# A change to a kernel

A Trainium2 kernel in raw Bass. Each change is traced through the code before it is run; then its result is given, and at the end why.

## The inputs

From the reference program:

~~~python
kernel_name = 'mk_metaformer_d4_conv_nhwc256_r4_f9f41d'
~~~

The reference program's inputs, by name, type and shape:

~~~text
x: float32 [2, 16, 16, 64]
L0_conv_in_proj_w: float32 [64, 256]
L0_conv_conv_w: float32 [128, 128, 3, 3]
L0_conv_conv_b: float32 [128]
L0_conv_xproj_w: float32 [192, 128]
L0_conv_dt_w: float32 [4, 128, 16]
L0_conv_dt_b: float32 [4, 128]
L0_conv_A_logs: float32 [4, 128, 16]
L0_conv_Ds: float32 [4, 128]
L0_conv_out_proj_w: float32 [128, 64]
L0_ffn_Wr: float32 [64, 8]
L0_ffn_br: float32 [8]
L0_ffn_ln_g: float32 [8, 64]
L0_ffn_ln_b: float32 [8, 64]
L0_ffn_W1: float32 [8, 64, 256]
L0_ffn_b1: float32 [8, 256]
L0_ffn_W2: float32 [8, 256, 64]
L0_ffn_b2: float32 [8, 64]
L1_conv_qkv_w: float32 [192, 64]
L1_conv_qkv_b: float32 [192]
L1_conv_proj_w: float32 [64, 64]
L1_conv_proj_b: float32 [64]
L1_conv_rpb: float32 [8, 13, 13]
L1_ffn_Wg: float32 [64, 8]
L1_ffn_bg: float32 [8]
L1_ffn_W1: float32 [8, 64, 256]
L1_ffn_b1: float32 [8, 256]
L1_ffn_W2: float32 [8, 256, 64]
L1_ffn_b2: float32 [8, 64]
L2_conv_W1: float32 [64, 16]
L2_conv_b1: float32 [16]
L2_conv_W2: float32 [16, 36]
L2_conv_b2: float32 [36]
L2_ffn_gate_w: float32 [64, 8]
L2_ffn_gate_b: float32 [8]
L2_ffn_w1: float32 [8, 64, 256]
L2_ffn_b1: float32 [8, 256]
L2_ffn_w2: float32 [8, 256, 64]
L2_ffn_b2: float32 [8, 64]
L3_conv_W: float32 [64, 64]
L3_ffn_gate_w: float32 [64, 16]
L3_ffn_gate_b: float32 [16]
L3_ffn_w1: float32 [16, 64, 128]
L3_ffn_w2: float32 [16, 64, 128]
L3_ffn_w3: float32 [16, 128, 64]
~~~

## The kernel

This version passes the check below. Parts that the changes do not touch are left out, as marked.

~~~python
from contextlib import ExitStack
import concourse.bass as bass
from concourse import mybir
import numpy as np
ALU = mybir.AluOpType
ACT = mybir.ActivationFunctionType
F32 = mybir.dt.float32
BF16 = mybir.dt.bfloat16
X_AXIS = mybir.AxisListType.X
P = 128
BATCH, SIDE, CH = 2, 16, 64
TOKENS = BATCH * SIDE * SIDE
# ... lines 13 to 15 left out
IMAGES, HALF, TPI = BATCH, TOKENS // BATCH, TOKENS // BATCH // P
# ... lines 17 to 22 left out
SEQ = SIDE * SIDE
PAIRS_PER_DIR = GROUPS * PER_GROUP // 2
# ... lines 25 to 27 left out
HEADS, HEAD_CH, WIN = 8, 8, 7
KEY_ROWS = 11
KEYS = KEY_ROWS * SIDE
KEY_HALF = KEYS // 2
KEY_ROW0 = [0, 5]
HEAD_SCALE = float(HEAD_CH) ** -0.5
UNITS = TB * HEADS
HEAD_PAIRS = HEADS // 2
TAPS, INV_GROUPS, INV_HID = 9, 4, 16
# ... lines 37 to 41 left out
NORMS = [(n, im) for n in range(1, 6) for im in range(IMAGES)] + [(6, 0), (7, 0), (6, 1), (7, 1)]
# ... lines 43 to 52 left out
TURNS = [turn for both in COPIED_AT for turn in both]
BC_AT = [PAIRS_PER_DIR * k + ii for k in range(DIRS - 1) for ii in (3, 5)]
def image_of(i):
    return (i - WHOLE) // UNITS_PER_IMAGE if i >= WHOLE else None
# ... lines 57 to 67 stand in the diff
    ctx = ExitStack()
    with ctx:
        def sb(name, shape, dt=F32):
            return ctx.enter_context(nc.sbuf_tensor(name, shape, dt))
        def sem(name):
            return ctx.enter_context(nc.semaphore(name))
        ps = ctx.enter_context(nc.psum_tensor("ps", [P, 8, BANK], F32))
        def bank(i):
            return ps[:, i, :]
# ... lines 77 to 84 left out
        def turn_bank(n, im):
            if n == 0:
                return bank(im)
            if (n, im) == (1, 0):
                return bank(7)
            if (n, im) == (1, 1):
                return bank(6)
            if (n, im) in ((4, 1), (5, 0)):
                return bank(7)
            if (n, im) == (7, 0):
                return bank(3)
            return bank(0)
# ... lines 97 to 102 left out
        def four_bank(im, q, t=0):
# ... lines 104 to 106 left out
        def img(v, im):
            return v[:, HALF * im:HALF * im + HALF]
        def of_image(im):
            return range(TPI * im, TPI * im + TPI)
        def norm_no(n, im):
            return NORMS.index((n, im)) + 1 if n else 0
# ... lines 113 to 128 left out
        def col(name, i=0):
            o = COLS_AT[name][0] + i
            return cols[:, o:o + 1]
        def colv(name):
            o, n = COLS_AT[name]
            return cols[:, o:o + n]
# ... lines 135 to 139 left out
        xt = sb("xt", [P, TOKENS])
# ... lines 141 to 148 left out
        aexp = sb("aexp", [P, 64])
        aneg = sb("aneg", [P, 64])
        w_out = sb("w_out", [P, CH])
        idle = sb("idle", [P, 512], BF16)
# ... lines 153 to 158 stand in the diff
        w_i1 = sb("w_i1", [P, INV_HID])
        w_i2 = sb("w_i2", [P, 5, P])
        w_pt = sb("w_pt", [P, CH])
        arena = sb("arena", [P, ARENA])
# ... lines 163 to 181 left out
        hid = view(0, 16 * HALF).rearrange("p (r l) -> p r l", l=HALF)
        yb = view(4096, 8 * HALF).rearrange("p (q l) -> p q l", l=HALF)
# ... lines 184 to 190 left out
        qf = view(0, 1024).rearrange("p (a l) -> p a l", a=2)
        kf = view(1024, 1024).rearrange("p (a l) -> p a l", a=2)
        sm = view(5120, 16 * KEYS).rearrange("p (r k) -> p r k", r=16)
        pr = view(7936, 16 * KEYS).rearrange("p (r k) -> p r k", r=16)
# ... lines 195 to 210 left out
        mx = sb("mx", [P, UNITS]); nmx = sb("nmx", [P, UNITS]); rsum = sb("rsum", [P, UNITS]); rrec = sb("rrec", [P, UNITS])
        load = {n: sem("l_" + n) for n in LOADS}
        dve_step, pool_step = sem("dve_step"), sem("pool_step")
        spread_var, unscale_ready, half_ready = sem("spread_var"), sem("unscale_ready"), sem("half_ready")
        var_ready, rstd_ready, ln_ready = sem("var_ready"), sem("rstd_ready"), sem("ln_ready")
        xt_padded, w_i2_padded = sem("xt_padded"), sem("w_i2_padded")
        xt_ps, resid = [sem("xt_ps_0"), sem("xt_ps_1")], sem("resid")
        xt_sb = [sem("xt_sb_act"), sem("xt_sb_dve")]
        zeroed = sem("zeroed")
        prep_ps, fdt_ps, aexp_ready, aneg_ready = sem("prep_ps"), sem("fdt_ps"), sem("aexp_ready"), sem("aneg_ready")
        fdt_sb, bias_seen, w1_scaled = sem("fdt_sb"), sem("bias_seen"), sem("w1_scaled")
        xi_ps, z_ps, xp_ready, conv_ps, u0_ready = sem("xi_ps"), sem("z_ps"), sem("xp_ready"), sem("conv_ps"), sem("u0_ready")
        zs_ready = sem("zs_ready")
        rev_ps, u_ready, dts_ps, delta_ready = sem("rev_ps"), sem("u_ready"), sem("dts_ps"), sem("delta_ready")
        delta_u_ready = [sem(f"delta_u_{k}") for k in range(DIRS)]
        u_back_ready = sem("u_back_ready")
        b1f_ready, hc_last = sem("b1f_ready"), sem("hc_last")
        bc_ps, bc_sb, diag_ready = sem("bc_ps"), sem("bc_sb"), sem("diag_ready")
        first_cols_zero, bias_half = sem("first_cols_zero"), sem("bias_half")
        dspread, uspread, exp_done = sem("dspread"), sem("uspread"), sem("exp_done")
        mul_done, scan_done, hc_done, sum_done = sem("mul_done"), sem("scan_done"), sem("hc_done"), sem("sum_done")
        gated_ready, proj_ps = sem("gated_ready"), sem("proj_ps")
        logits, gap, gap_act, count_read = (sem(n) for n in ("logits", "gap", "gap_act", "count_read"))
        hid_ps, hid_ready, y_ready, y_turned, comb = (sem(n) for n in ("hid_ps", "hid_ready", "y_ready", "y_turned", "comb"))
        yb_act, yb_dve = sem("yb_act"), sem("yb_dve")
        acc_ready, gate_ready, last_four = sem("acc_ready"), sem("gate_ready"), sem("last_four")
        logits_read = sem("logits_read")
        oh_ready, count_ps = sem("oh_ready"), sem("count_ps")
# ... lines 239 to 246 stand in the diff
        def high(v2d):
            return v2d.bitcast(BF16).rearrange("p (l two) -> p l two", two=2)[:, :, 1]
        def tiles(v, n=TB):
            return v.rearrange("p (t e) -> p t e", t=n)
        def spread_last(v, n):
            return v.unsqueeze(2).to_broadcast([v.shape[0], v.shape[1], n])
        def probs_copy(eng, u):
            eng.wait_ge(pt_ps, u + 1)
# ... lines 255 to 262 stand in the diff
        def segments(v):
            return v.rearrange("p s (j l) -> p (s j) l", l=SEQ)
        def states_of(i):
            h = states[i % STATE_SLOTS]
# ... lines 267 to 270 left out
        def token_row(i, v):
# ... lines 272 to 274 left out
            return img(bc[:, k, v], image_of(i)).unsqueeze(1).to_broadcast([P, 4, SEQ])
# ... lines 276 to 281 left out
        def delta_u(eng, k):
            if k == 2:
                eng.wait_ge(u_ready, 1)
            elif k:
                eng.wait_ge(u_back_ready, 1 + k // 2)
            eng.wait_ge(delta_ready, k + 1)
            eng.tensor_tensor(dd[:, k, 1], dd[:, k, 0], u[:, k], ALU.mult).then_inc(delta_u_ready[k], 1)
# ... lines 289 to 292 left out
        def _(sp):
            def get(name, dst, src):
                sp.dma_start(dst, src).then_inc(load[name], 16)
# ... lines 296 to 313 left out
            get("rpb", bias[:], d["rpb"])
# ... lines 315 to 326 left out
            for im in range(IMAGES):
                sp.wait_ge(resid, len(NORMS) + 1 + im)
# ... lines 329 to 332 left out
        def _(pool):
            def norm_scale(n, im):
                tt = slice(TPI * im, TPI * im + TPI)
                pool.wait_ge(var_ready, norm_no(n, im) + 1)
                pool.tensor_tensor(rstd[:, 0, tt], ve[:, 0, tt], mhalf[:, 0, tt], ALU.pow).then_inc(rstd_ready, 1)
# ... lines 338 to 343 left out
            pool.memset(xt[:], 0.0).then_inc(xt_padded, 1)
# ... lines 345 to 354 left out
            def times_b_on_pool(n):
# ... lines 356 to 361 left out
                pool.tensor_tensor(states_of(j), inputs, token_row(j, 0), ALU.mult).then_inc(pool_mul, 1)
            delta_u(pool, 2)
            for i in range(PAIRS - HC_ON_DVE):
# ... lines 365 to 367 left out
                elif i % PAIRS_PER_DIR == 0:
# ... lines 369 to 371 left out
                if i == PAIRS - 3:
                    norm_scale(1, 0)
# ... lines 374 to 376 left out
                pool.tensor_tensor(hc_of(i), states_of(i), token_row(i, 1), ALU.mult).then_inc(hc_done, 1)
# ... lines 378 to 383 left out
            def last_quarter():
                i = PAIRS - 1
                pool.wait_ge(sum_done, (i - HC_SLOTS) // 2 + 1)
                pool.wait_ge(scan_done, PAIRS)
                pool.tensor_tensor(hc_of(i)[:, 3], states_of(i)[:, 3], img(bc[:, DIRS - 1, 1], 1), ALU.mult).then_inc(hc_done, 1)
            last_quarter()
            norm_scale(1, 1)
# ... lines 391 to 403 stand in the diff
            sums = [0]
            def summed(ins):
                sums[0] += 1
                ins.then_inc(acc_ready, 1)
# ... lines 408 to 414 left out
            norm_scale(7, 1)
# ... lines 416 to 441 left out
        def _(act):
            act.wait_ge(xt_padded, 1)
            def turned(n):
                m = P if n % 2 else CH
                act.wait_ge(xt_ps[0], n + 1)
                act.activation(xt[0:m, 0:HALF], turn_bank(n, 0)[0:m, 0:HALF], ACT.Copy).then_inc(xt_sb[0], 1)
            act.preload_act_table(ACT.Exp)
            turned(0)
            act.wait_ge(prep_ps, 1)
            act.activation(aexp[:], bank(4)[:, 0:64], ACT.Exp).then_inc(aexp_ready, 1)
            act.wait_ge(aexp_ready, 1)
            act.activation(aneg[:], aexp[:], ACT.Copy, scale=-1.0).then_inc(aneg_ready, 1)
            act.preload_act_table(ACT.Silu)
# ... lines 455 to 460 stand in the diff
            for k in range(DIRS):
                act.wait_ge(dts_ps, k + 1)
                act.activation(dd[:, k, 0], bank(k), ACT.Softplus, bias=col("dt_b", k)).then_inc(delta_ready, 1)
            act.preload_act_table(ACT.Exp)
            def bc_copy(q):
                act.wait_ge(bc_ps, q + 1)
                act.activation(bc[:, q // 2, q % 2], bank(7), ACT.Copy).then_inc(bc_sb, 1)
            def input_copy(turn):
# ... lines 469 to 472 left out
                act.activation(copied[n % 2][:, s], bank(7), ACT.Copy).then_inc(copied_sb, 1)
            def decays(i):
# ... lines 475 to 477 left out
                if i >= WHOLE:
                    for s in range(2):
                        act.wait_ge(dspread, tiles_done(i) + 3 + s)
                        for j in range(2):
# ... lines 482 to 484 left out
                            act.activation(a, a, ACT.Exp, scale=aneg[:, q:q + 1]).then_inc(exp_done, 1)
                    return
                for s, (g, m) in enumerate(pair_tiles[i]):
# ... lines 488 to 490 left out
                    act.activation(a, a, ACT.Exp, scale=aneg[:, q:q + 1]).then_inc(exp_done, 1)
            decays(0)
            bc_copy(1)
            for i in range(1, PAIRS):
                k, ii = divmod(i, PAIRS_PER_DIR)
                decays(i)
                if i == 1:
                    act.wait_ge(rev_ps, 1)
                    act.activation(u[:, 1], bank(7), ACT.Copy).then_inc(u_back_ready, 1)
                if i == 2:
                    act.wait_ge(u_back_ready, 1)
                    act.activation(grid(u[:, 3]), columns_first(u[:, 1]), ACT.Copy).then_inc(u_back_ready, 1)
# ... lines 503 to 506 left out
                if i >= PAIRS - 4:
# ... lines 508 to 510 left out
                    act.activation(o, o, ACT.Copy, scale=col("ln_g", p)).then_inc(w1_scaled, 1)
            def attended(im):
                act.wait_ge(pv, HEAD_PAIRS * im + HEAD_PAIRS)
                act.activation(at[:, im], bank(7), ACT.Copy).then_inc(at_sb, 1)
            def experts(f, im, func):
                stage = IMAGES * f + im
                base = 16 * stage
                for j in range(16):
                    act.wait_ge(hid_ps, base + j + 1)
                    p, q = divmod(j, 4)
                    blk = 4 * p + 2 * (q % 2) + q // 2
                    b1 = b1f[:, blk:blk + 1] if f == 0 else col(f"b1_{f}", blk)
                    if stage == 2 and j == 4:
                        attended(1)
                    act.activation(hid[:, j], hid_bank(stage, j)[:, 0:HALF], func, bias=b1).then_inc(hid_ready, 1)
                    if j == (11 if stage == 0 else 5 if stage == 1 else 3):
                        second_gate(f, im)
                    if j == 7:
                        biased_output(f, im, 0)
                    if j == 11 and stage == 0:
                        biased_output(f, im, 1)
                    if j == 11 and im == 1:
                        turned(LN_OF_FFN[f] + 1)
                biased_output(f, im, 2)
                if im == 0:
                    biased_output(f, im, 3)
            def biased_output(f, im, p):
                act.wait_ge(y_ready, 4 * (IMAGES * f + im) + p + 1)
                act.activation(yb[:, p], bank(y_bank(IMAGES * f + im, p))[:, 0:HALF], ACT.Identity, bias=col(f"b2_{f}", p)).then_inc(yb_act, 1)
            def second_gate(f, im):
                act.wait_ge(gap, IMAGES * f + im + 1)
                if f != 2:
                    tt = slice(TPI * im, TPI * im + TPI)
                    act.activation(th[:, tt], m2[:, tt], ACT.Tanh, scale=-0.5).then_inc(gap_act, 1)
                else:
                    ee = slice(16 * im, 16 * im + 16)
                    act.activation(ex[:, ee], dl[:, ee], ACT.Exp).then_inc(gap_act, 1)
            turned(1)
            act.preload_act_table(ACT.Gelu)
            act.wait_ge(b1f_ready, 1)
# ... lines 551 to 556 stand in the diff
                    act.activation(img(kf[:, a], im), bank(7 if im else 4)[:, HALF * a:HALF * a + HALF], ACT.Identity,
                                   bias=col("k_b", a)).then_inc(k_sb, 1)
            keys(0)
            for v in range(IMAGES * HEAD_PAIRS):
# ... lines 561 to 563 left out
                for unit in range(4 * v, 4 * v + 4):
                    act.activation(pr[:, unit % 16], sm[:, unit % 16], ACT.Exp, bias=nmx[:, unit:unit + 1],
                                   accum_out=rsum[:, unit:unit + 1]).then_inc(prob, 1)
                if v == 1:
# ... lines 568 to 578 stand in the diff
            act.preload_act_table(ACT.Exp)
            act.wait_ge(zeroed, 4)
            def involution(im):
                act.wait_ge(xt_sb[im], 5)
                act.activation(xpp[0:CH, im, 1:SIDE + 1, 1:SIDE + 1], square_of(img(xt[0:CH], im)), ACT.Copy).then_inc(pad_ready, 1)
                act.wait_ge(ih_ps, im + 1)
                act.activation(img(ih, im)[0:INV_HID], bank(1)[0:INV_HID, 0:HALF], ACT.Identity,
                               bias=col("b_i1")[0:INV_HID]).then_inc(ih_sb, 1)
            involution(0)
            involution(1)
            turned(5)
            experts(2, 0, ACT.Relu)
            experts(2, 1, ACT.Relu)
            act.preload_act_table(ACT.Silu)
            turned(7)
            def output_copy(im, q):
                act.wait_ge(y_ready, 24 + 4 * im + q + 1)
                act.activation(yb[:, 2 * q:2 * q + 2], bank(5 + q % 2).rearrange("p (g l) -> p g l", g=2), ACT.Copy).then_inc(yb_act, 1)
# ... lines 597 to 611 left out
        def _(pe):
            def keep_warm(n, into=5):
                for _ in range(n):
                    pe.matmul(bank(into), idle[:, 0:P], idle[:], start=True, stop=True)
            def turn(n, im):
                m = P if n % 2 else CH
                for t in of_image(im):
                    pe.wait_ge(ln_ready, t + 1 if n == 0 else TPI * norm_no(n, im) + TPI + t % TPI + 1)
                    last = pe.transpose(turn_bank(n, im)[0:m, (t % TPI) * P:(t % TPI + 1) * P], xn[:, t, 0:m], ident)
                last.then_inc(xt_ps[im], 1)
            def turned(n, im):
                pe.wait_ge(xt_sb[im], n + 1)
# ... lines 624 to 627 left out
            keep_warm(11, 6)
# ... lines 629 to 639 left out
            for im in range(IMAGES):
                turned(0, im)
            pe.wait_ge(xt_padded, 1)
            pe.matmul(bank(1), w_in[:, 0:INNER], xt[:], start=True, stop=True).then_inc(xi_ps, 1)
            pe.matmul(bank(6), w_in[:, INNER:], xt[:], start=True, stop=True).then_inc(z_ps, 1)
# ... lines 645 to 677 left out
            def w1_block(f, blk):
                p, q = divmod(blk, 4)
                half, o = (q // 2, (2 * p + q % 2) * P) if f < 3 else (blk // 16, blk % 16 * P)
                return w1[f][CH * half:CH * half + CH, o:o + P]
            def bias_blocks(n):
# ... lines 683 to 686 left out
                half = n // 4
# ... lines 688 to 704 left out
            def spread_delta(i):
                if i >= WHOLE:
                    for j in range(2):
                        for s, (g, m) in enumerate(four_tiles[i][j]):
                            rows_ = slice(32 * g, 32 * g + 32)
                            src = img(dd[rows_, i // PAIRS_PER_DIR, 0], image_of(i))[:, 1:SEQ]
                            dst = decay_banks(i)[:, s, SEQ * j + 1:SEQ * j + SEQ]
                            pe.matmul(dst, spread[rows_, m], src, start=True, stop=True).then_inc(dspread, 1)
                    return
                for s, (g, m) in enumerate(pair_tiles[i]):
                    rows_ = slice(32 * g, 32 * g + 32)
                    src = dd[rows_, i // PAIRS_PER_DIR, 0].rearrange("p (b l) -> p b l", b=2)[:, :, 1:SEQ]
                    dst = decay_banks(i)[:, s].rearrange("p (b l) -> p b l", b=2)[:, :, 1:SEQ]
                    pe.matmul(dst, spread[rows_, m], src, start=True, stop=True).then_inc(dspread, 1)
# ... lines 719 to 743 left out
            def spread_to_copy(turn):
# ... lines 745 to 748 left out
                pe.wait_ge(bc_sb, 2 + sum(at < TURNS[turn] for at in BC_AT))
# ... lines 750 to 804 left out
            for i in range(PAIRS):
# ... lines 806 to 825 left out
                if k < DIRS - 1 and ii in (3, 5):
                    pe.wait_ge(copied_sb, sum(turn < i for turn in TURNS))
# ... lines 828 to 833 left out
            def logits_of(f, im):
                n = E_OF[f]
                for t in of_image(im):
                    last = pe.matmul(logits_bank(f, im)[:, (t % TPI) * n:(t % TPI + 1) * n], xt[:, t * P:(t + 1) * P], wr[f][:],
                                     start=True, stop=True)
                last.then_inc(logits, 1)
            def hidden(f, im, p):
                base = 16 * (IMAGES * f + im)
                for j in (4 * p, 4 * p + 2):
                    if j >= 4:
                        pe.wait_ge(hid_ready, base + j - 2)
                    elif base == 0 and j == 0:
                        pe.wait_ge(mul_done, products_by_dve(PAIRS - 1))
                    elif base == 0:
                        pe.wait_ge(scan_done, PAIRS - 1)
                    blk = 4 * p + (j % 4) // 2
                    pe.matmul(hid_bank(IMAGES * f + im, j)[:, 0:HALF], w1_block(f, blk), img(xt[0:CH], im), start=True, stop=True)\
                      .then_inc(hid_ps, 1)
                    pe.matmul(hid_bank(IMAGES * f + im, j + 1)[:, 0:HALF], w1_block(f, blk + 2), img(xt[CH:P], im), start=True, stop=True)\
                      .then_inc(hid_ps, 1)
            def down(f, im, p):
                stage = IMAGES * f + im
                base = 16 * stage
                if p == 2:
                    pe.wait_ge(yb_act, outputs_by_act(stage) + 1)
# ... lines 859 to 862 left out
                for q in range(4):
# ... lines 864 to 866 left out
                    last = pe.matmul(ps[o:o + CH, y_bank(stage, p), 0:HALF], w2[f][:, 4 * p + 2 * (q % 2) + q // 2], hid[:, j],
                                     start=(q < 2), stop=(q >= 2), skip_group_check=True)
                last.then_inc(y_ready, 1)
            def output_turn(f, im, p):
                stage = IMAGES * f + im
                if stage == 0:
                    pe.wait_ge(yb_act, p + 1)
                elif output_on_act(stage, p):
                    pe.wait_ge(yb_act, outputs_by_act(stage) + p // 2 + p % 2 + 1)
                else:
                    pe.wait_ge(yb_dve, outputs_by_dve(stage) + p // 2 + 1)
                if p == 0:
                    pe.wait_ge(logits_read, stage + 1)
                    if f == 2:
                        pe.wait_ge(count_read, im + 1)
                if p < 3 and 3 * stage + p:
                    pe.wait_ge(comb, 3 * stage + p)
                for t in range(TPI):
                    last = pe.transpose(bank(7 if p < 3 else 0)[:, t * P:(t + 1) * P], yb[:, p, t * P:(t + 1) * P], ident)
                last.then_inc(y_turned, 1)
# ... lines 887 to 895 left out
            def experts(f, im, ahead):
                n = LN_OF_FFN[f]
                stage = IMAGES * f + im
                got(f"wr_{f}", f"w2_{f}", f"w1_{f}")
                if im == 0 and stage != 2:
                    hidden(f, 0, 0)
                hidden(f, im, 1)
                if stage == 2:
                    attention_out(1)
                if f == 2:
                    position_count(im)
                down(f, im, 0)
                hidden(f, im, 2)
                if im == 0:
                    turn(n, 1)
                elif stage != 5:
                    turn(n + 1, 0)
                down(f, im, 1)
                if stage == 5:
                    turn(6, 0)
                output_turn(f, im, 0)
                if stage == 5:
                    project(0)
                hidden(f, im, 3)
                turned(n + im, 1 - im)
                if im == 0:
                    logits_of(f, 1)
# ... lines 923 to 930 stand in the diff
                    pe.wait_ge(resid, norm_no(7, 0))
                output_turn(f, im, 3)
            def attention_out(im):
                pe.wait_ge(at_sb, im + 1)
                if im:
                    pe.wait_ge(logits_read, 3)
                for a in range(2):
                    for t in range(TPI):
                        o = HALF * a + P * t
                        last = pe.matmul(bank(0)[:, t * CH:(t + 1) * CH], at[:, im, o:o + P], w_pr[:, a],
                                         start=(a == 0 and t == 0), stop=(a == 1 and t == TPI - 1), skip_group_check=True)
                last.then_inc(apr_ps, 1)
            def project(im):
                turned(6, im)
# ... lines 945 to 953 stand in the diff
                    last.then_inc(qk_ps, 1)
            def projected_values(im):
                if im:
                    pe.wait_ge(q_sb, 4)
                for t in of_image(im):
                    for kb in range(2):
                        k0 = im * SEQ + KEY_ROW0[t % 2] * SIDE + kb * KEY_HALF
                        o = (2 * (t % TPI) + kb) * CH
                        last = pe.matmul(bank(0 if im else 5)[0:KEY_HALF, o:o + CH], xt[:, k0:k0 + KEY_HALF], w_v[:], start=True, stop=True)
                last.then_inc(v_ps, 1)
            def pair(v):
                im, m = divmod(v, HEAD_PAIRS)
# ... lines 966 to 973 stand in the diff
                    k0 = im * SEQ + KEY_ROW0[t % 2] * SIDE
                    o = 256 * (t % TPI)
                    for i, h in enumerate(heads):
                        r, a = slice(32 * (h % 4), 32 * (h % 4) + 32), h // 4
                        last = pe.matmul(bank(1 + 2 * (v % 2) + i)[:, o:o + KEYS], qf[r, a, t * P:(t + 1) * P],
# ... lines 979 to 987 stand in the diff
                        for kb in range(2):
                            o = (2 * w + kb) * P
                            last = pe.transpose(bank(5 + u % 2)[0:KEY_HALF, o:o + P],
                                                pr[:, (TPI * u + w) % 16, kb * KEY_HALF:(kb + 1) * KEY_HALF], ident)
                    last.then_inc(pt_ps, 1)
            def values_of_four(v):
                im = v // HEAD_PAIRS
                if v == 0:
                    pe.wait_ge(k_sb, 4)
                for i in range(2):
                    pe.wait_ge(pt_sb[i], v + 2)
                for w in range(TPI):
                    for kb in range(2):
                        for n in range(2):
                            for i, h in enumerate(pair(v + n)[1]):
                                o, c = 32 * (h % 4), HALF * (h // 4) + P * w
# ... lines 1004 to 1008 left out
            turned(1, 0)
# ... lines 1010 to 1022 left out
            output_turn(0, 0, 0)
# ... lines 1024 to 1026 left out
            turned(1, 1)
            logits_of(0, 1)
            output_turn(0, 0, 1)
            pe.wait_ge(yb_act, 3)
            hidden(0, 1, 0)
# ... lines 1032 to 1048 stand in the diff
                    scores(v + 2)
                if v == 1:
                    projected_values(1)
                if v == HEAD_PAIRS + 1:
                    pe.wait_ge(v_sb, 2)
                if v and v % 2 == 0:
# ... lines 1055 to 1063 stand in the diff
            logits_of(1, 0)
            got("wr_1", "w2_1", "w1_1")
            hidden(1, 0, 0)
            values_of_four(IMAGES * HEAD_PAIRS - 2)
            def involution_hidden(im):
                got("w_i1")
                pe.matmul(bank(1)[0:INV_HID, 0:HALF], w_i1[:], img(xt, im), start=True, stop=True).then_inc(ih_ps, 1)
            experts(1, 0, lambda: hidden(1, 1, 0))
            experts(1, 1, lambda: involution_hidden(0))
            got("w_i2")
            def tap_weights(im):
                pe.wait_ge(ih_sb, im + 1)
                for r in range(5):
                    m = P if r < 4 else CH
                    pe.matmul(bank(2 + r)[0:m, 0:HALF], w_i2[:, r, 0:m], img(ih, im), start=True, stop=True).then_inc(wq_ps, 1)
# ... lines 1079 to 1089 left out
            keep_warm(2, 7)
# ... lines 1091 to 1093 left out
            turned(4, 1)
# ... lines 1095 to 1100 left out
            turned(5, 0)
# ... lines 1102 to 1104 left out
            experts(2, 0, lambda: hidden(2, 1, 0))
            experts(2, 1, lambda: turn(7, 0))
            turned(7, 0)
            got("wr_3", "w2_3", "w1_3")
            def gates(im, jj):
# ... lines 1110 to 1113 left out
                for j in (2 * jj, 2 * jj + 1):
                    o = HALF * (j % 2)
                    pe.matmul(bank(a)[:, o:o + HALF], w1_block(3, j), img(xt[0:CH], im), start=True, stop=True)
                    last = pe.matmul(bank(a + 1)[:, o:o + HALF], w1_block(3, 16 + j), img(xt[CH:P], im), start=True, stop=True)
                last.then_inc(hid_ps, 1)
            def down_four(im, q):
                base = 96 + 8 * im
                if q >= 2:
                    pe.wait_ge(yb_act, outputs_by_act(IMAGES * 3) + 4 * im + q - 1)
                for p in (2 * q, 2 * q + 1):
                    pe.wait_ge(hid_ready, base + p + 1)
                    for side in range(2):
                        o = CH * side
                        last = pe.matmul(ps[o:o + CH, 5 + q % 2, HALF * (p % 2):HALF * (p % 2) + HALF], w2[3][:, 2 * p + side],
                                         hid[:, 2 * p + side], start=True, stop=True, skip_group_check=True)
                last.then_inc(y_ready, 1)
            def four_turned(im, q):
                pe.wait_ge(yb_act, outputs_by_act(IMAGES * 3) + 4 * im + q + 1)
# ... lines 1132 to 1137 left out
                elif q == 2 and im:
# ... lines 1139 to 1143 left out
                for t in range(TPI):
                    for g in range(2):
                        last = pe.transpose(four_bank(im, q, t)[:, HALF * t + P * g:HALF * t + P * g + P],
# ... lines 1147 to 1190 left out
        def _(dve):
# ... lines 1192 to 1200 left out
            def norm(n, im):
                src = x[:, n]
# ... lines 1203 to 1210 left out
                if n == 1:
                    dve.tensor_scalar(ve[:, 0, tt], mv[:, tt, 1], 1.0 + EPS[1], EPS[1] * EPS[1], ALU.mult, ALU.add).then_inc(var_ready, 1)
# ... lines 1213 to 1229 left out
            def turned(n):
                m = P if n % 2 else CH
                dve.wait_ge(xt_ps[1], n + 1)
                dve.tensor_copy(xt[0:m, HALF:], turn_bank(n, 1)[0:m, 0:HALF]).then_inc(xt_sb[1], 1)
# ... lines 1234 to 1277 left out
            def times_b(i):
# ... lines 1279 to 1285 left out
                dve.tensor_tensor(states_of(i), inputs if i < WHOLE else segments(inputs), token_row(i, 0), ALU.mult).then_inc(mul_done, 1)
            def add(n, im, src, sem_, count):
# ... lines 1288 to 1291 left out
            def gate_states(im):
                dve.wait_ge(sum_done, PAIRS // 2 if im else (WHOLE + UNITS_PER_IMAGE) // 2)
                dve.wait_ge(zs_ready, 1)
                dve.tensor_tensor(img(gated, im), img(bank(6), im), img(zs, im), ALU.mult).then_inc(gated_ready, 1)
            times_b(1)
            times_b(0)
            for i in range(PAIRS):
# ... lines 1299 to 1303 left out
                if i == PAIRS - 4:
                    dve.wait_ge(bias_seen, 1)
                    dve.tensor_tensor(b1f[:], bank(7)[:, 0:16], colv("b1_0"), ALU.add).then_inc(b1f_ready, 1)
# ... lines 1307 to 1317 left out
                dve.tensor_tensor_scan(h, decay_banks(i).rearrange("p s l -> p (s l)"), h,
                                       0.0, ALU.mult, ALU.add).then_inc(scan_done, 1)
            last_c = img(bc[:, DIRS - 1, 1], 1).unsqueeze(1).to_broadcast([P, 2, SEQ])
            for i in range(PAIRS - HC_ON_DVE, PAIRS):
                dve.wait_ge(scan_done, i + 1)
                dve.wait_ge(sum_done, (i - HC_SLOTS) // 2 + 1)
                dve.tensor_tensor(hc_of(i)[:, 0:2], states_of(i)[:, 0:2], last_c, ALU.mult).then_inc(hc_last, 1)
                dve.tensor_tensor(hc_of(i)[:, 2], states_of(i)[:, 2], img(bc[:, DIRS - 1, 1], 1), ALU.mult).then_inc(hc_last, 1)
# ... lines 1326 to 1383 left out
            def router_weights(f, im):
# ... lines 1385 to 1389 left out
                if f == 2:
                    dve.wait_ge(count_ps, im + 1)
                    dve.scalar_tensor_tensor(out=c2[:, ee], in0=bank(7)[:, 64:64 + n], scalar=float(CAPACITY), in1=oh1[:, ee],
                                             op0=ALU.is_le, op1=ALU.mult).then_inc(count_read, 1)
                    dve.wait_ge(count_read, im + 1)
                    link(dve.tensor_tensor(tiles(ww[:, ee], TPI), tiles(c2[:, ee], TPI), spread_last(i2[:, tt], e_n), ALU.mult))
                else:
                    dve.wait_ge(gap_act, stage + 1)
                    mark(dve.tensor_scalar(wa[:, tt], th[:, tt], 0.5, 0.5, ALU.mult, ALU.add))
                    link(dve.tensor_scalar(wc[:, tt], th[:, tt], -0.5, 0.5, ALU.mult, ALU.add))
                    mark(dve.tensor_tensor(tiles(wr1[:, ee], TPI), tiles(oh1[:, ee], TPI), spread_last(wa[:, tt], e_n), ALU.mult))
                    link(dve.tensor_tensor(tiles(wr2[:, ee], TPI), tiles(oh2[:, ee], TPI), spread_last(wc[:, tt], e_n), ALU.mult))
                    link(dve.tensor_tensor(ww[:, ee], wr1[:, ee], wr2[:, ee], ALU.add))
            def biased_output(f, im, p):
                dve.wait_ge(y_ready, 4 * (IMAGES * f + im) + p + 1)
                dve.tensor_scalar(yb[:, p], bank(y_bank(IMAGES * f + im, p))[:, 0:HALF], col(f"b2_{f}", p), None, ALU.add).then_inc(yb_dve, 1)
            added = [None] * TPI
            def weigh(f, im, src, e, out_, first, end, done):
                n, e_n = LN_OF_FFN[f], E_OF[f]
                for t in range(TPI):
                    in0 = src[:, t]
                    w = ww[:, n_weight(f, im, t, e):n_weight(f, im, t, e) + 1]
                    if not first:
                        dve.wait_ge(*added[t])
                        ins = dve.scalar_tensor_tensor(out=out_[:, t], in0=in0, scalar=w, in1=out_[:, t], op0=ALU.mult, op1=ALU.add)
                    elif f == 2:
                        ins = dve.tensor_scalar(out_[:, t], in0, w, None, ALU.mult)
                    else:
                        ins = dve.scalar_tensor_tensor(out=out_[:, t], in0=in0, scalar=w, in1=x[:, n, TPI * im + t],
                                                       op0=ALU.mult, op1=ALU.add)
# ... lines 1420 to 1427 left out
            def combine(f, im, p):
# ... lines 1429 to 1433 left out
                for half in range(2):
                    src = bank(7 if p < 3 else 0)[:, 0:HALF].rearrange("p (t c) -> p t c", t=TPI)[:, :, CH * half:CH * half + CH]
                    if p < 3:
                        done = (comb, 3 * stage + p + 1)
                    elif f == 2:
# ... lines 1439 to 1441 left out
                    weigh(f, im, src, 2 * p + half, out_, p == 0 and half == 0, half == 1, done)
            def resid_no(n, im):
                return len(NORMS) + 1 + im if n == 8 else norm_no(n, im)
            def finish_tests(im):
# ... lines 1446 to 1449 left out
                mark(dve.tensor_scalar(nan_a[:, cc], y, FLT_MAX, 1.0e4, ALU.is_gt, ALU.mult))
                mark(dve.tensor_scalar(nan_b[:, cc], y, -FLT_MAX, -1.0e4, ALU.is_lt, ALU.mult))
                mark(dve.tensor_scalar(finite[:, cc], y, 0.0, 0.0, ALU.mult, ALU.is_equal))
# ... lines 1453 to 1462 left out
            def experts(f, im):
                n = LN_OF_FFN[f]
                if im == 0:
                    if f:
                        norm(n, 1)
                    normed_rows(n, 1)
                    router_second(f, 0)
                    turned(n)
                    router_weights(f, 0)
                else:
                    norm(n + 1, 0)
                    router_second(f, 1)
                    normed_rows(n + 1, 0)
                    router_weights(f, 1)
                outputs_weighed(f, im)
            def outputs_weighed(f, im):
                if f or im:
                    biased_output(f, im, 1)
                combine(f, im, 0)
                if f == 2 and im == 1:
                    add(6, 0, bank(0), proj_ps, 3)
                    norm(7, 0)
                    normed_rows(7, 0)
# ... lines 1486 to 1495 stand in the diff
            v_b = row("v_b")[0:KEY_HALF].unsqueeze(1).to_broadcast([KEY_HALF, 4, CH])
# ... lines 1497 to 1506 stand in the diff
                dve.wait_ge(zeroed, 2)
                dve.tensor_tensor(vz[:, 4 * im:4 * im + 4, :, 0:HEAD_CH],
                                  bank(0 if im else 5)[0:KEY_HALF, 0:HALF].rearrange("p (u h c) -> p u h c", u=4, h=HEADS),
                                  v_b.rearrange("p u (h c) -> p u h c", h=HEADS), ALU.add).then_inc(v_sb, 1)
            def masked_scores(v):
                im, m = divmod(v, HEAD_PAIRS)
                for i in range(2):
                    dve.wait_ge(score, 2 * v + i + 1)
                    for t in range(TPI):
# ... lines 1516 to 1518 left out
                        dve.tensor_tensor_reduce(sm[:, unit % 16], bank(1 + 2 * (v % 2) + i)[:, 256 * t:256 * t + KEYS],
                                                 bias[:, t, 2 * m + i], 1.0, -3.0e38, ALU.add, ALU.max, mx[:, unit:unit + 1])\
                           .then_inc(masked, 1)
                dve.wait_ge(masked, 4 * v + 4)
                dve.tensor_scalar(nmx[:, 4 * v:4 * v + 4], mx[:, 4 * v:4 * v + 4], -1.0, None, ALU.mult).then_inc(negmax, 1)
# ... lines 1524 to 1529 stand in the diff
                settle()
                dve.tensor_tensor(x[:, 3, tt], with_bias(im)[0], bank(0)[:, 0:TPI * CH].rearrange("p (t c) -> p t c", t=TPI), ALU.add)\
                   .then_inc(resid, 1)
# ... lines 1533 to 1540 left out
            turned(1)
            spread_variance(1)
            outputs_weighed(0, 0)
            experts(0, 1)
# ... lines 1545 to 1549 left out
            turned(2)
            inverse_sums(0)
            values_biased(0)
            for v in range(2, IMAGES * HEAD_PAIRS):
# ... lines 1554 to 1560 stand in the diff
                    for im in range(IMAGES):
                        xb, src = with_bias(im)
                        mark(dve.tensor_tensor(xb, src, pr_b, ALU.add))
                probs_copy(dve, 2 * (v - 2) + 1)
# ... lines 1565 to 1572 stand in the diff
            experts(1, 0)
            experts(1, 1)
            def lower_taps(im):
                dve.wait_ge(xt_sb[im], 5)
                dve.wait_ge(zeroed, 4)
                dve.tensor_copy(xpp[CH:P, im, 1:SIDE + 1, 0:SIDE], square_of(img(xt[0:CH], im))).then_inc(pad_ready, 1)
            def tap_products(im, *blocks):
                dve.wait_ge(pad_ready, 2 * im + 2)
                for r in blocks:
# ... lines 1582 to 1584 left out
                    for half, tap in enumerate(taps[:1] if whole else taps):
                        dy, dx = divmod(tap, 3)
                        rows_ = slice(0, P) if whole else slice(CH * half, CH * half + CH)
                        dx -= half
                        last = dve.tensor_tensor(square_of(img(prod[:, r], im)[rows_]), square_of(bank(2 + r)[rows_, 0:HALF]),
                                                 xpp[rows_, im, dy:dy + SIDE, dx:dx + SIDE], ALU.mult)
# ... lines 1591 to 1596 left out
            turned(4)
# ... lines 1598 to 1606 left out
            experts(2, 0)
            finish_tests(0)
            finish(0)
            experts(2, 1)
            def gate_mul(im, j):
                base = 96 + 8 * im
                dve.wait_ge(gate_ready, 8 * im + j + 1)
                dve.tensor_tensor(hid[:, 2 * j:2 * j + 2], gate[:, j % 2].rearrange("p (q l) -> p q l", q=2),
                                  bank(2 + 2 * (j % 2)).rearrange("p (q l) -> p q l", q=2), ALU.mult).then_inc(hid_ready, 1)
            def weighted_four(im, q):
# ... lines 1617 to 1619 left out
                dve.tensor_tensor(four[im][q].rearrange("p (t e c) -> p t e c", t=TPI, e=4),
                                  four_bank(im, q).rearrange("p (t e c) -> p t e c", t=TPI, e=4), w, ALU.mult)\
                   .then_inc(comb if q < 3 else last_four, 1)
            def last_four_weighted():
# ... lines 1624 to 1627 left out
                for t in range(TPI):
                    w = ww[:, o + E_OF[3] * t + 12:o + E_OF[3] * t + 16].unsqueeze(2).to_broadcast([P, 4, CH])
                    dve.wait_ge(y_turned, 24 + 4 + 3 + t + 1)
                    mark(dve.tensor_tensor(by[:, t], four_bank(1, 3, t)[:, HALF * t:HALF * t + HALF].rearrange("p (e c) -> p e c", e=4),
                                           w, ALU.mult))
# ... lines 1633 to 1649 left out
            turned(6)
# ... lines 1651 to 1701 left out
        for half, tap in enumerate(taps):
# ... lines 1703 to 1720 left out
def lay_out(a):
# ... lines 1722 to 1737 left out
    half = xproj.shape[0] // 2
# ... lines 1739 to 1811 left out
~~~

## The check

Each version is built for the chip and then run in the instruction-level simulator with its race detector on. The run must end, and the outputs must be finite and agree with the reference within bounds. A version can fail by a data race, a semaphore race, a deadlock, NaN or inf, wrong values, a read of memory that it has not written, or a refusal by the build. The simulator fills memory that was never written with NaN and refuses most reads of bytes that still belong to an earlier tile.

## Change 1, to the kernel above

~~~diff
--- before.py
+++ after.py
@@ -57,11 +57,11 @@
 def tiles_done(i):
     return 2 * min(i, WHOLE) + 4 * max(i - WHOLE, 0)
 def outputs_by_act(stage):
-    return 2 * stage + (stage + 1) // 2 + min(stage, 1)
+    return sum(output_on_act(before, p) for before in range(stage) for p in range(4))
 def outputs_by_dve(stage):
-    return 2 * stage - (stage + 1) // 2 - min(stage, 1)
+    return 4 * stage - outputs_by_act(stage)
 def output_on_act(stage, p):
-    return p % 2 == 0 or stage == 0 or (stage % IMAGES == 0 and p == 3)
+    return p % 2 == 0 or stage == 0 or (p == 3 and (stage == 1 or stage % IMAGES == 0))
 def products_by_dve(i):
     return sum(p not in ON_POOL for p in range(i + 1))
 def build(nc, d, out):
@@ -153,6 +153,7 @@
         wr = [sb(f"wr_{f}", [P, E_OF[f]]) for f in range(4)]
         b1f = sb("b1f", [P, 16])
         w_qk = sb("w_qk", [P, 4, P])
+        q_bias = sb("q_bias", [P, 2])
         w_v = sb("w_v", [P, CH])
         w_pr = sb("w_pr", [P, 2, CH])
         bias = sb("bias", [P, 2, HEADS, KEYS])
@@ -239,8 +240,9 @@
         pool_mul, copied_ps, copied_sb = sem("pool_mul"), sem("copied_ps"), sem("copied_sb")
         qk_ps, v_ps, q_sb, k_sb, v_sb = (sem(n) for n in ("qk_ps", "v_ps", "q_sb", "k_sb", "v_sb"))
         score, masked, negmax, prob, pt_ps, pt_sb, pv = (sem(n) for n in ("score", "masked", "negmax", "prob", "pt_ps", "pt_sb", "pv"))
+        q_bias_ready = sem("q_bias_ready")
         inverse, normed, apr_ps = (sem(n) for n in ("inverse", "normed", "apr_ps"))
-        at_sb = sem("at_sb")
+        at_sb, last_normed = sem("at_sb"), sem("last_normed")
         ih_ps, ih_sb, pad_ready, wq_ps, prod_ready, inv_ps = (sem(n) for n in ("ih_ps", "ih_sb", "pad_ready", "wq_ps", "prod_ready", "inv_ps"))
         stored, y_summed = sem("stored"), sem("y_summed")
         block = ctx.enter_context(nc.Block())
@@ -255,8 +257,8 @@
             if u >= 4:
                 eng.wait_ge(pv, u // 2 - 1)
             src, dst = bank(5 + u % 2)[0:KEY_HALF], pt[:, u % 4]
-            if u % 2 == 0:
-                eng.activation(dst, src, ACT.Copy).then_inc(pt_sb[0], 1)
+            if u % 2 == 0 or u == 2 * IMAGES * HEAD_PAIRS - 3:
+                eng.activation(dst, src, ACT.Copy).then_inc(pt_sb[u % 2], 1)
             else:
                 eng.tensor_copy(dst, src).then_inc(pt_sb[1], 1)
         pt_sb = [sem("pt_sb_act"), sem("pt_sb_dve")]
@@ -391,13 +393,11 @@
             unscaled(1)
             norm_scale(2, 0)
             norm_scale(2, 1)
-            for v in range(IMAGES * HEAD_PAIRS):
-                if v == IMAGES * HEAD_PAIRS - 1:
-                    norm_scale(3, 0)
+            for v in range(IMAGES * HEAD_PAIRS - 1):
                 pool.wait_ge(inverse, v + 1)
                 w = pr[:, 4 * (v % 4):4 * (v % 4) + 4]
                 pool.tensor_tensor(w, w, spread_last(rrec[:, 4 * v:4 * v + 4], KEYS), ALU.mult).then_inc(normed, 1)
-            for n, im in NORMS[5:-1]:
+            for n, im in NORMS[4:-1]:
                 norm_scale(n, im)
             def by_expert(im, q):
                 return four[im][q].rearrange("p (t e c) -> p t e c", t=TPI, e=4)
@@ -455,6 +455,7 @@
             act.wait_ge(z_ps, 1)
             act.activation(zs, bank(6), ACT.Silu).then_inc(zs_ready, 1)
             act.wait_ge(load["cols"], 16)
+            act.activation(q_bias[:], colv("q_b"), ACT.Copy, scale=HEAD_SCALE).then_inc(q_bias_ready, 1)
             act.wait_ge(conv_ps, 1)
             act.activation(u[:, 0], bank(3), ACT.Silu, bias=col("conv_b")).then_inc(u0_ready, 1)
             act.preload_act_table_set("softplus")
@@ -551,6 +552,12 @@
             experts(0, 0, ACT.Gelu)
             experts(0, 1, ACT.Gelu)
             act.preload_act_table(ACT.Exp)
+            biased_output(0, 1, 3)
+            act.wait_ge(q_bias_ready, 1)
+            act.wait_ge(qk_ps, 1)
+            for a in range(2):
+                act.activation(img(qf[:, a], 0), bank(3)[:, HALF * a:HALF * a + HALF], ACT.Identity, bias=q_bias[:, a:a + 1],
+                               scale=HEAD_SCALE).then_inc(q_sb, 1)
             def keys(im):
                 act.wait_ge(qk_ps, 2 * im + 2)
                 for a in range(2):
@@ -568,11 +575,10 @@
                     keys(1)
                 if v == HEAD_PAIRS + 1:
                     attended(0)
-                if v == IMAGES * HEAD_PAIRS - 1:
-                    act.preload_act_table(ACT.Gelu)
                 if v >= 1:
                     probs_copy(act, 2 * v - 2)
-            turned(3)
+            probs_copy(act, 2 * IMAGES * HEAD_PAIRS - 3)
+            act.preload_act_table(ACT.Gelu)
             probs_copy(act, 2 * IMAGES * HEAD_PAIRS - 2)
             experts(1, 0, ACT.Gelu)
             experts(1, 1, ACT.Gelu)
@@ -923,8 +929,12 @@
                 down(f, im, 2)
                 output_turn(f, im, 1)
                 down(f, im, 3)
-                ahead()
-                output_turn(f, im, 2)
+                if stage == 1:
+                    output_turn(f, im, 2)
+                    ahead()
+                else:
+                    ahead()
+                    output_turn(f, im, 2)
                 if im == 0:
                     pe.wait_ge(logits_read, stage + 2)
                 if stage == 5:
@@ -945,9 +955,9 @@
                 for t in of_image(im):
                     last = pe.matmul(bank(0)[:, (t % TPI) * CH:(t % TPI + 1) * CH], xt[:, t * P:(t + 1) * P], w_pt[:], start=True, stop=True)
                 last.then_inc(proj_ps, 1)
-            def queries_keys(im):
+            def queries_keys(im, *sides):
                 got("w_qk")
-                for w in range(2):
+                for w in sides:
                     for a in range(2):
                         last = pe.matmul(bank(7 * w if im else 3 + w)[:, HALF * a:HALF * a + HALF], w_qk[:, 2 * w + a], img(xt, im),
                                          start=True, stop=True)
@@ -966,8 +976,10 @@
                 return im, (2 * m, 2 * m + 1)
             def scores(v):
                 im, heads = pair(v)
-                pe.wait_ge(q_sb, 2 * im + 2)
-                pe.wait_ge(k_sb, 2 * im + 2)
+                m = v % HEAD_PAIRS
+                ready = 1 if m == 0 else 2
+                pe.wait_ge(q_sb, 2 * im + ready)
+                pe.wait_ge(k_sb, 2 * im + ready)
                 if v >= 2:
                     pe.wait_ge(masked, 4 * (v - 1))
                 for t in of_image(im):
@@ -979,9 +991,12 @@
                                          kf[r, a, k0:k0 + KEYS], start=True, stop=True)
                         if t % TPI == TPI - 1:
                             last.then_inc(score, 1)
-            def probs_turn(v):
-                pe.wait_ge(normed, v + 1)
-                for u in (2 * v, 2 * v + 1):
+            def probs_turn(v, *halves):
+                if v == IMAGES * HEAD_PAIRS - 1:
+                    pe.wait_ge(last_normed, 1)
+                else:
+                    pe.wait_ge(normed, v + 1)
+                for u in (2 * v + half for half in halves):
                     if v:
                         pe.wait_ge(pt_sb[u % 2], v)
                     for w in range(TPI):
@@ -1032,17 +1047,18 @@
             output_turn(0, 0, 2)
             pe.wait_ge(logits_read, 2)
             output_turn(0, 0, 3)
-            experts(0, 1, lambda: queries_keys(0))
+            experts(0, 1, lambda: queries_keys(0, 0))
+            queries_keys(0, 1)
             got("w_v", "w_pr")
             projected_values(0)
             scores(0)
             scores(1)
             pe.wait_ge(comb, 3 * IMAGES)
-            keep_warm(9, 7)
+            keep_warm(5, 7)
             turn(2, 1)
             scores(2)
             turned(2, 1)
-            queries_keys(1)
+            queries_keys(1, 0, 1)
             pe.wait_ge(v_sb, 1)
             for v in range(IMAGES * HEAD_PAIRS):
                 if v and v + 2 < IMAGES * HEAD_PAIRS:
@@ -1055,9 +1071,10 @@
                     if v == HEAD_PAIRS + 2:
                         pe.wait_ge(at_sb, 1)
                     values_of_four(v - 2)
+                probs_turn(v, 0)
                 if v == IMAGES * HEAD_PAIRS - 1:
                     turn(3, 0)
-                probs_turn(v)
+                probs_turn(v, 1)
                 if v == HEAD_PAIRS + 1:
                     attention_out(0)
             turned(3, 0)
@@ -1486,10 +1503,8 @@
                 combine(f, im, 1)
                 if im == 0:
                     router_top(f, 1)
-                else:
+                elif f:
                     biased_output(f, im, 3)
-                if f == 0 and im == 1:
-                    queries(0)
                 combine(f, im, 2)
                 combine(f, im, 3)
             pr_b = row("pr_b").unsqueeze(1).to_broadcast([P, TPI, CH])
@@ -1497,10 +1512,11 @@
             def with_bias(im):
                 tt = slice(TPI * im, TPI * im + TPI)
                 return nan_a[:, P * im:P * im + P].rearrange("p (t c) -> p t c", t=TPI), x[:, 2, tt]
-            def queries(im):
+            def second_queries():
+                im = 1
                 dve.wait_ge(qk_ps, 2 * im + 1)
                 for a in range(2):
-                    dve.tensor_scalar(img(qf[:, a], im), bank(0 if im else 3)[:, HALF * a:HALF * a + HALF], col("q_b", a), HEAD_SCALE,
+                    dve.tensor_scalar(img(qf[:, a], im), bank(0)[:, HALF * a:HALF * a + HALF], col("q_b", a), HEAD_SCALE,
                                       ALU.add, ALU.mult).then_inc(q_sb, 1)
             def values_biased(im):
                 dve.wait_ge(v_ps, im + 1)
@@ -1524,6 +1540,14 @@
             def inverse_sums(v):
                 dve.wait_ge(prob, 4 * v + 4)
                 dve.reciprocal(rrec[:, 4 * v:4 * v + 4], rsum[:, 4 * v:4 * v + 4]).then_inc(inverse, 1)
+            def last_normalised():
+                v = IMAGES * HEAD_PAIRS - 1
+                dve.wait_ge(inverse, v + 1)
+                w = pr[:, 4 * (v % 4):4 * (v % 4) + 4]
+                dve.tensor_tensor(w, w, spread_last(rrec[:, 4 * v:4 * v + 4], KEYS), ALU.mult).then_inc(last_normed, 1)
+            def first_turned():
+                dve.wait_ge(xt_ps[0], 3 + 1)
+                dve.tensor_copy(xt[0:P, 0:HALF], turn_bank(3, 0)[0:P, 0:HALF]).then_inc(xt_sb[0], 1)
             def attended(im):
                 tt = slice(TPI * im, TPI * im + TPI)
                 dve.wait_ge(apr_ps, im + 1)
@@ -1554,7 +1578,7 @@
                 masked_scores(v)
                 inverse_sums(v - 1)
                 if v == 2:
-                    queries(1)
+                    second_queries()
                 if v == 3:
                     values_biased(1)
                 if v == 4:
@@ -1565,8 +1589,9 @@
             attended(0)
             norm(3, 0)
             inverse_sums(IMAGES * HEAD_PAIRS - 1)
+            last_normalised()
             normed_rows(3, 0)
-            probs_copy(dve, 2 * (IMAGES * HEAD_PAIRS - 2) + 1)
+            first_turned()
             probs_copy(dve, 2 * (IMAGES * HEAD_PAIRS - 1) + 1)
             router_top(1, 0)
             attended(1)
~~~

### Trace

1. The hunks in the diff's order.
- `outputs_by_act`, `outputs_by_dve` and `output_on_act`: stage 1, p 3 goes to ACT. Thresholds on `yb_act` and `yb_dve` change.
- New SBUF `q_bias` [P,2]; new semaphores `q_bias_ready` and `last_normed`.
- `probs_copy`: u=13 uses `eng.activation` and increments `pt_sb[1]`.
- Pool: normalisation runs v 0..6; the norms resume at `NORMS[4:-1]`.
- ACT: `q_bias` is made; `biased_output(0, 1, 3)` and image 0's queries are added (bank 3, `qf`, `q_sb`); `turned(3)` goes and copy 13 arrives.
- PE: in stage 1 `output_turn` 2 precedes `ahead()`. `queries_keys` takes sides, `scores` has lower thresholds for m=0, `probs_turn` is split, and keep_warm into bank 7 drops from 9 to 5.
- DVE: `queries(0)` and the stage 1 p 3 copy are removed. `last_normalised` and `first_turned` are added, and copy 13 is removed.

2. Do the output counts match the emitters? ACT emits 4 for stage 0 (p 0..3), then for stage 1 p 0, p 2 in `experts`, then p 3 after it: 3. Stages 2..5 give 3, 2, 3, 2. The prefix sums at stages 0..6 are 0, 4, 7, 10, 12, 15, 17, and the DVE prefix is 0, 0, 1, 2, 4, 5, 7. Stage 1's `output_turn` waits: p 0 for 4+0+0+1=5, p 2 for 4+1+0+1=6, p 3 for 4+1+1+1=7, p 1 for `yb_dve` 1. Stage 3 waits for `yb_dve` 3 and 4; DVE still emits p 3 there under `elif f:`. Stage 5 waits for 6 and 7. The f=3 waits start from 17, the real total. The waits inside `down` at lines 859-862 are left out; the printed one, `outputs_by_act(stage) + 1`, is 5 for stage 1 and means p 0 was read.

3. Can ACT overwrite `yb[:, 3]` while stage 0's transpose reads it? ACT waits `y_ready` 8. PE reaches `down(0,1,3)` after `output_turn(0, 0, 3)`, and the Trainium skill's TensorE page says matmuls start and complete in program order. The new write is ordered. PE's later write to bank 5 in `projected_values(0)` follows `output_turn(0,1,3)`, which waited `yb_act` 7, so the y bank was read.

4. Is `q_bias` right and written in time? `(q + b) * s` becomes `q * s + b * s`, which is what ACT's `func(scale * in + bias)` gives with `q_bias = q_b * HEAD_SCALE`. The source is indexed by `col("q_b", a)` for a=0,1, so two columns fit. The write stands after `load["cols"]`, and the first read waits `q_bias_ready` 1. The bias is a [P,1] fp32 operand, legal. `q_bias` holds 8 bytes per partition; the total cannot be formed.

5. `qf` is `view(0,1024)`, over `hid` blocks 0..3. Could ACT's queries destroy `hid` before PE's stage 1 down products read it? ACT's preceding `biased_output(0,1,3)` waits `y_ready` 8, incremented by the last matmul of `down(0,1,3)`. All four downs are complete. `keys(0)` comes later on the same queue.

6. The `qk_ps` count: `then_inc` stands inside the side loop. `queries_keys(0,0)` gives 1, `(0,1)` gives 2, `(1,0,1)` gives 3 and 4. ACT's queries wait 1, `keys(0)` 2, `second_queries` 3, `keys(1)` 4. The banks are 3 and 4 for image 0, 0 and 7 for image 1, and the readers name the same. Image 0's matmuls read `xt` after `turned(2,0)`, inside `experts(0,1)` before `ahead()`.

7. Do the lower `scores` thresholds let PE read half-built operands? v=0 uses heads 0,1, so a=`h // 4`=0, written by the first increment of `q_sb` and of `k_sb`. It writes banks 1 and 2. v=1 writes banks 3 and 4, the ones ACT reads for a=1 too, but m=1 waits for 2 and 2, so both reads are over. v=4 waits 3 and 3, reads a=0 of image 1, and writes banks 1 and 2 after `masked` 12. v=5 waits 4. Nothing partial is read.

8. `q_sb` now has ACT for 1,2 and DVE for 3,4. Can a DVE increment stand in for an ACT one? `second_queries` waits `qk_ps` 3, which PE issues after `scores(1)` waited `q_sb` 2. The order is fixed.

9. `pt_sb[1]` has DVE for u=1..11, ACT for 13, DVE for 15. ACT's increment 7 needs `pt_ps` 14; PE's transpose of u=13 waited `pt_sb[1]` 6. DVE's increment 8 needs `pt_ps` 16; PE's u=15 waited 7. `values_of_four(4)` waits 6 before u=13 is transposed, and `values_of_four(6)` waits 8. The destination `pt[:, 1]` was last used by u=9; ACT waits `pv` 13//2-1=5, the threshold u=12 already uses. Bank 6 is not rewritten until u=15's wait is met.

10. `xt_sb[0]`: ACT gives 3 by `turned(2)`, DVE gives 4, ACT gives 5 by `turned(4)`. DVE waits `xt_ps[0]` 4 from `turn(3,0)`, after PE's `turned(2,0)` saw 3. ACT waits `xt_ps[0]` 5 from `turn(4,0)`, issued after PE's `turned(3,0)` saw 4. The `xt` image 0 write follows all earlier PE reads by queue order, and its reads afterwards wait for 4. In bank 0, DVE's own `attended(0)` read precedes `normed_rows(3,0)`, which feeds `turn(3,0)`; the next writer follows PE's `turned(3,0)`.

11. `last_normalised`: v=7 covers `pr` slots 12..15 and `rrec[28:32]`. `inverse_sums(7)` waited `prob` 32, and `inverse` 8 covers the same-engine read of the reciprocal. PE waits `last_normed` 1 instead of `normed` 8, and no printed line still waits for `normed` 8. Pool gives 7, which v=6 needs. ACT's wait before it reuses `pr` slots is in lines 561-563, left out, and is not changed.

12. Pool norms: `NORMS[4]` is (3,0), and (3,0) was removed from the loop, so each is done once, in order. Pool's v=6 needs `inverse` 7, given by DVE in its v=7 trip, before `norm(3,0)`.

13. Is there a cycle at the tail? DVE: `attended(0)`, norm, inverse, `last_normed`, normed rows, `first_turned`, copy 15. PE: u=14 (`last_normed`, `pt_sb[0]` 7 from copy 12), `turn(3,0)`, u=15 (`pt_sb[1]` 7 from ACT's 13), `turned(3,0)`. ACT: 12, 13, then 14. ACT's 13 needs only PE's v=6. `attended(0)` needs PE's v=5. Every wait points backward.

14. Is there one at stage 1's end? PE's `output_turn` 2 needs `comb` 5 and `yb_act` 6; DVE's combine 1 depends on `output_turn` 1, already issued. PE's `output_turn` 3 needs `yb_act` 7, and ACT's p 3 precedes its wait on `qk_ps`. keep_warm writes bank 7 after `comb` 6, so combine 2 has read it. Then `scores(0)` gets its operands from ACT without DVE. No cycle.

15. Weighing: counts, arithmetic, banks and mixed-engine semaphores all close on printed lines. The riskiest new access is ACT's write of `qf` over `hid`, closed by `act` waiting `y_ready` 8 in `biased_output(0, 1, 3)`. Residual risk lies in lines 859-862 and in the SBUF total. The forecast is that the version will pass.

Verdict before the run: it passes the check (chance of passing: 88 in 100).

### Result

The version passed the check.

## Why change 1 passed

A near version failed with a semaphore race:

~~~text
SemaphoreRace: DVE (I-3193) increments semaphore 220:normed from 7 to 8 and is not ordered after PE (I-1944)'s wait for it >= 7, which can be met by Pool (I-262) (incremented it to 7) and also by this update: on hardware the wait may pass after either.
~~~

From that version to this one:

~~~diff
--- before.py
+++ after.py
@@ -241,6 +241,7 @@
         qk_ps, v_ps, q_sb, k_sb, v_sb = (sem(n) for n in ("qk_ps", "v_ps", "q_sb", "k_sb", "v_sb"))
         score, masked, negmax, prob, pt_ps, pt_sb, pv = (sem(n) for n in ("score", "masked", "negmax", "prob", "pt_ps", "pt_sb", "pv"))
+        q_bias_ready = sem("q_bias_ready")
         inverse, normed, apr_ps = (sem(n) for n in ("inverse", "normed", "apr_ps"))
-        at_sb, q_bias_ready = sem("at_sb"), sem("q_bias_ready")
+        at_sb, last_normed = sem("at_sb"), sem("last_normed")
         ih_ps, ih_sb, pad_ready, wq_ps, prod_ready, inv_ps = (sem(n) for n in ("ih_ps", "ih_sb", "pad_ready", "wq_ps", "prod_ready", "inv_ps"))
         stored, y_summed = sem("stored"), sem("y_summed")
@@ -992,5 +993,8 @@
                             last.then_inc(score, 1)
             def probs_turn(v, *halves):
-                pe.wait_ge(normed, v + 1)
+                if v == IMAGES * HEAD_PAIRS - 1:
+                    pe.wait_ge(last_normed, 1)
+                else:
+                    pe.wait_ge(normed, v + 1)
                 for u in (2 * v + half for half in halves):
                     if v:
@@ -1541,5 +1545,5 @@
                 dve.wait_ge(inverse, v + 1)
                 w = pr[:, 4 * (v % 4):4 * (v % 4) + 4]
-                dve.tensor_tensor(w, w, spread_last(rrec[:, 4 * v:4 * v + 4], KEYS), ALU.mult).then_inc(normed, 1)
+                dve.tensor_tensor(w, w, spread_last(rrec[:, 4 * v:4 * v + 4], KEYS), ALU.mult).then_inc(last_normed, 1)
             def first_turned():
                 dve.wait_ge(xt_ps[0], 3 + 1)
~~~

The place most easily broken is the handover of the last normalisation from Pool to DVE. In `last_normalised`, DVE waits only for `inverse` 8, which DVE itself raises. Its `attended(0)` needs only `attention_out(0)`, which PE issues at v=5. Nothing makes DVE follow Pool's v=6 product or PE's wait for `normed` 7.

In the near version DVE's product did `.then_inc(normed, 1)`. With Pool at 6, DVE's increment could bring `normed` to 7 and release PE to transpose `pr` slots 8..11 before Pool had scaled them. The message names this pair: DVE's increment from 7 to 8, and PE's wait for `>= 7`, which either Pool or DVE can meet.

Here DVE increments `last_normed` and `probs_turn` waits `pe.wait_ge(last_normed, 1)` for v=7. `normed` then has one incrementing engine, Pool, in queue order from 1 to 7, so each wait has one meaning. The rule, that a wait which one increment meets must not be met in its place by an unordered increment of another engine, comes from the message. That the chip would read unscaled slots is likely, not run.

The trace in hindsight. The forecast was right. Step 11 decides it: "PE waits last_normed 1 instead of normed 8", with "Pool gives 7", leaves one incrementing engine on `normed`. It does not say why sharing would fail: DVE has no order against PE's wait for 7 or Pool's increment to 7. Steps 8, 9 and 10 ask that question for `q_sb`, `pt_sb[1]` and `xt_sb[0]`, and their counts recompute. Steps 2, 3, 11 and 13 lean partly on left-out lines (`down`'s waits, `y_bank`, ACT's reuse waits for `pr`, `normed_rows`). The pass settles those doubts and the SBUF total for the checker; it settles nothing about the chip.

To carry over. When the last trip of a loop moves to another engine, check whether its increment stays on the loop's semaphore, and if so whether it is ordered after the consumer's wait for the previous count or after the increments that wait counted.
